# A change to a kernel

A Trainium2 kernel in raw Bass. Each change is traced through the code before it is run; then its result is given, and at the end why.

## The inputs

From the reference program:

~~~python
kernel_name = 'mk_conv_preact_d4_conv_nchw1024_r2_3c9fa2'
~~~

The reference program's inputs, by name, type and shape:

~~~text
x: float32 [8, 512, 32, 32]
L0_conv_conv_w: float32 [512, 537]
L0_conv_conv_b: float32 [512]
L1_conv_in_proj_w: float32 [1536, 512]
L1_conv_in_proj_b: float32 [1536]
L1_conv_dw_w: float32 [512, 1, 3]
L1_conv_dw_b: float32 [512]
L1_conv_dbc_w: float32 [34, 512]
L1_conv_dbc_b: float32 [34]
L1_conv_A_log: float32 [2, 8]
L1_conv_Dparam: float32 [2]
L1_conv_mobius: float32 [2, 4]
L1_conv_out_proj_w: float32 [512, 512]
L1_conv_out_proj_b: float32 [512]
L2_conv_weight: float32 [512, 512]
L2_conv_bias: float32 [512, 1]
L3_conv_weight: float32 [512, 512]
L3_conv_bias: float32 [512, 1]
~~~

## The kernel

This version passes the check below. Parts that the changes do not touch are left out, as marked.

~~~python
from contextlib import ExitStack
import numpy as np
import concourse.bass as bass
from concourse import mybir
F32, F16, I32 = mybir.dt.float32, mybir.dt.float16, mybir.dt.int32
ALU, ACT, AX = mybir.AluOpType, mybir.ActivationFunctionType, mybir.AxisListType
P = 128
B, C, H, W = 8, 512, 32, 32
N = H * W
KC = C // P
HALF = 512
NT = N // P
S, HEADS = 8, 2
# ... lines 14 to 18 left out
TAPS = 25
ROWS_T = P // W
WIN = 2 * P
PITCH = WIN + 4
EPS = 1e-5
REACH = 2 * W + 2
# ... lines 25 to 71 left out
def build(nc, d):
    at, packed = constants()
    with ExitStack() as ctx:
# ... lines 75 to 78 left out
        w_hi = {"L0": sb("w0_hi", [P, KC, C], F16), "in": sb("win_hi", [P, KC, 3 * C], F16),
                "L2": sb("w2_hi", [P, KC, C], F16), "L3": sb("w3_hi", [P, KC, C], F16)}
        w_lo = {"L0": sb("w0_lo", [P, KC, C], F16), "in": sb("win_lo", [P, KC, 3 * C], F16),
                "L2": sb("w2_lo", [P, KC, C], F16), "L3": sb("w3_lo", [P, KC, C], F16)}
# ... lines 83 to 89 left out
        ident, upto, after, same8, after8 = map(const, ("ident", "upto", "after", "same8", "after8"))
        x = sb("x", [P, KC, N])
        x_next = sb("x_next", [P, KC, N])
# ... lines 93 to 117 left out
        norm_row = sb("norm_row", [NT, P])[:, :]
        zero_pad = sb("zero_pad", [2, REACH])[:, :]
        def pair(t):
            v = t[:, 0:KC * N].bitcast(F16).rearrange("p (a k n) -> p a k n", a=2, k=KC)
            return v[:, 0], v[:, 1]
        even_hi, even_lo = pair(even)
        odd_hi, odd_lo = pair(odd)
        conv_in = even[:, 0:KC * (N + 2)].rearrange("p (b n) -> p b n", b=KC)
        conv_out = res[:, 2:4, :]
        yscan = even[:, 0:KC * N].rearrange("p (h c d) -> p h c d", h=HEADS, c=NT)
# ... lines 128 to 130 left out
        gram = rows[:, 0:NT * PITCH].rearrange("p (t w) -> p t w", t=NT)
        near = rows[:, NT * PITCH:NT * (PITCH + 2 * REACH + 1)].rearrange("p (t j) -> p t j", t=NT)
        near_shifts = bass.AP(near.tensor, near.offset, [list(near.ap[0]), [2 * REACH + 1, NT], [W, 5], [1, 5]])
        factors = rows[:, NT * (PITCH + 2 * REACH + 1):NT * (PITCH + 2 * REACH + 1) + 2 * NT * TAPS] \
            .rearrange("p (a t k) -> p a t k", a=2, t=NT)
        corr_tok = work2[:, 3 * HALF:3 * HALF + NT * TAPS].rearrange("p (t k) -> p t k", t=NT)
        corr3 = work[:, N:N + NT * 96].rearrange("p (t a k) -> p t a k", t=NT, a=3)
        xn = x_next[:, :, :].rearrange("p k n -> p (k n)")
        pfac, qfac, pT, qT = (xn[:, a * N:(a + 1) * N] for a in range(4))
        mmat = work[:, 0:N]
        diag = work[:, N:2 * N]
        normed = work[:, :].rearrange("p (b n) -> p b n", b=4)
        tmp = work2[:, 0:3 * HALF].rearrange("p (b n) -> p b n", b=3)
        hst = work2[:, :].rearrange("p (c d) -> p c d", c=7)
        bdbc_sb = sb("bdbc_sb", [P, HEADS * J])
# ... lines 146 to 157 stand in the diff
        d_scan = [nc.dram_tensor(f"d_scan{h}", (N, ROW), F32, kind="Internal").ap() for h in range(HEADS)]
        d_score = nc.dram_tensor("d_score", (P, HEADS * NT), F32, kind="Internal").ap()
        d_y = [nc.dram_tensor(f"d_y{h}", (N, DH), F32, kind="Internal").ap() for h in range(HEADS)]
        B0, BIN, BCONV, BOUT, BL2, BL3, TAP, WMAX, SCL, INV = 0, 4, 16, 20, 24, 28, 32, 44, 48, 52
        WI = {"L0": 0, "in": 1, "L2": 2, "L3": 3}
        names = """w_in_L0 w_in_in w_in_L2 w_in_L3 w_hi_L0 w_hi_in w_hi_L2 w_hi_L3 w_lo_L0 w_lo_in w_lo_rest
# ... lines 164 to 170 stand in the diff
            yt_mm y_gate y_res silu2 half_in""".split()
        s = {n: sem(n) for n in names}
        per = dict(x_in=16 * KC, x_out=16 * KC, gn_raw=36, first_raw=12, first_stat=4, first_sum=1, first_step=4, first_rstd=1, first_bias=1,
# ... lines 174 to 181 stand in the diff
                   fac_8=5 * HEADS, fac_diag=HEADS, fac_tp=4 * HEADS, fac_ptq=4 * HEADS, mm_m=2 * HEADS,
                   m_ev=2 * HEADS, dh_mm=4 * HEADS, h_st=7 * HEADS, y_mm=4 * HEADS, y_ev=4 * HEADS,
                   y_out0=16, y_out1=16, y_in0=16 * NT, y_in1=16 * NT, yt_mm=KC, y_gate=2 * KC, y_res=2 * KC, silu2=8)
        CMP_STEPS = 3 * NT + 2 * NT - 2 + 1
        SCORES = 5 + 2 * 14
        primed = {"x_out": 16}
        def wait(eng, name, i, n):
            if n or name in primed:
# ... lines 190 to 201 stand in the diff
            eng.tensor_tensor(x[:, o, c], src[:, o, c], tmp[:, u % 3, :], ALU.add).then_inc(s[added(u)[0]], 1)
        def split_n(g, n):
            return 8 * g + n + 1
        def in_unit_at(q):
# ... lines 206 to 208 left out
        wsrc = {"L0": (d["w0t"], C), "in": (d["wint"], 3 * C), "L2": (d["w2t"], C), "L3": (d["w3t"], C)}
        flat = lambda t: t[:, :, :].rearrange("p k n -> p (k n)")
        stage = {"L0": flat(x)[:, 0:KC * C], "L2": flat(res)[:, KC * C:2 * KC * C], "L3": odd[:, 0:KC * C]}
        in_stage = [flat(gate)[:, 0:3 * C], flat(gate)[:, 3 * C:6 * C], flat(res)[:, 0:3 * C], flat(x)[:, 5 * C:8 * C]]
        wchunks = {}
        for name in ("L0", "L2", "L3"):
# ... lines 215 to 217 left out
        score_rows = (odd[:, KC * C:KC * C + HEADS * N], xn[:, 0:HEADS * N])
        cmp_room = (rows[:, 0:N + 2 * P], xn[:, HEADS * N:(HEADS + 1) * N + 2 * P])
# ... lines 220 to 225 left out
        def _(eng):
            def weights(name):
                src, n = wsrc[name]
                for k, v in wchunks[name]:
                    eng.dma_start(v, src[k * P:(k + 1) * P, :]).then_inc(s["w_in_" + name], 16)
            weights("L0")
            eng.wait_ge(s["pad_zero"], 1)
            eng.dma_start(bass.AP(d_norm.tensor, d_norm.offset, [[N + REACH, 2], [1, REACH]]), zero_pad).then_inc(s["pad_out"], 16)
            eng.wait_ge(s["pad_out"], 16)
# ... lines 235 to 237 left out
            for k in range(KC):
                eng.dma_start(x_next[:, k, :], d["x"][0, k * P:(k + 1) * P, :]).then_inc(s["x_in"], 16)
            weights("in")
            weights("L2")
            weights("L3")
            eng.dma_start(w_dbc[:, :, :], d["wdbct"].rearrange("(k p) o -> p k o", p=P)).then_inc(s["par_in"], 16)
            eng.dma_start(w_out[:, :, :], d["woutt"].rearrange("(k p) o -> p k o", p=P)).then_inc(s["par_in"], 16)
# ... lines 245 to 265 stand in the diff
                    eng.dma_start(rows4[:, h], d_scan[h].rearrange("(c p) r -> p c r", p=P)).then_inc(s[f"scanrows{h}"], 16)
                for h in range(HEADS):
                    wait(eng, "y_ev", i, 4 * (h + 1))
                    eng.dma_start(d_y[h].rearrange("(c p) r -> p c r", p=P), yscan[:, h]).then_inc(s[f"y_out{h}"], 16)
                if not last:
                    wait(eng, "y_mm", i, 4 * HEADS)
                    for k in range(KC):
                        eng.dma_start(x_next[:, k, :], d["x"][bass.ds(i + 1, 1), k * P:(k + 1) * P, :].rearrange("a p n -> (a p) n")).then_inc(s["x_in"], 16)
                for k in range(KC):
                    wait(eng, added(28 + k)[0], i, added(28 + k)[1])
                    eng.dma_start(d["out"][bass.ds(i, 1), k * P:(k + 1) * P, :].rearrange("a p n -> (a p) n"), x[:, k, :]).then_inc(s["x_out"], 16)
# ... lines 277 to 280 left out
            eng.wait_ge(s["x_out"], B * per["x_out"] + primed["x_out"])
        @block.gpsimd
        def _(eng):
            eng.sem_inc(s["x_out"], primed["x_out"])
            eng.memset(corr_stage, 0.0).then_inc(s["w_corrz"], 1)
            eng.memset(zero_pad, 0.0).then_inc(s["pad_zero"], 1)
# ... lines 287 to 296 left out
            def image(i, last):
                first = isinstance(i, int) and i == 0
                eng.memset(gram[:, :, 0:2], 0.0).then_inc(s["gram_pad"], 1)
                eng.memset(gram[:, :, 2 + WIN:PITCH], 0.0).then_inc(s["gram_pad"], 1)
                eng.memset(gram[:, 0, 2:2 + 64], 0.0).then_inc(s["gram_pad"], 1)
                eng.memset(gram[:, NT - 1, 2 + WIN - 64:2 + WIN], 0.0).then_inc(s["gram_pad"], 1)
                wait(eng, "gn_split", i, 8)
                eng.nop(nofuse=True)
                eng.memset(corr3[:, :, :, TAPS:], 0.0).then_inc(s["gram_pad"], 1)
                wait(eng, "norm_max", i, 1)
                eng.tensor_tensor(square[:, 1, :], square[:, 0, :], minus_half.broadcast_to([P, NT]), ALU.pow).then_inc(s["norm_pow"], 1)
                if first:
# ... lines 309 to 316 stand in the diff
                eng.memset(conv_in[:, :, 0:N + 2:N + 1], 0.0).then_inc(s["conv_pad"], 1)
                wait(eng, "row_ready", i, 1)
                wait(eng, "tok_ev", i, KC)
                eng.nop(nofuse=True)
                for h in range(HEADS):
                    if first:
                        eng.wait_ge(s["p_rank"], h + 1)
                        eng.nop(nofuse=True)
                    for t in range(NT):
                        eng.indirect_dma_start(d_scan[h], bass.IndirectOffsetOnAxis(ap=rank[:, h, t:t + 1], axis=0),
# ... lines 327 to 334 left out
                def gather(h):
# ... lines 336 to 338 left out
                    for t in range(NT):
                        eng.indirect_dma_start(ytok[h][:, t, :], None, d_y[h],
                                               bass.IndirectOffsetOnAxis(ap=rank[:, h, t:t + 1], axis=0)).then_inc(s[f"y_in{h}"], 16)
# ... lines 342 to 345 left out
                for u in range(8, 12):
                    add(eng, i, u, x, 32)
# ... lines 348 to 360 left out
        def _(eng):
# ... lines 362 to 377 left out
            scale = lambda name: par[:, SCL + WI[name]:SCL + WI[name] + 1]
            eng.wait_ge(s["w_scl"], 4)
            for k, v in wchunks["L0"]:
                act(w_hi["L0"][:, k, :], v, ACT.Copy, scale=scale("L0")).then_inc(s["w_hi_L0"], 1)
            for r in range(3):
                act(w_corr[32 * r:32 * r + 32, :], corr_stage[32 * r:32 * r + 32, :], ACT.Copy, scale=par[32 * r:32 * r + 32, SCL:SCL + 1]).then_inc(s["w_hi_L0"], 1)
            eng.wait_ge(s["score_out"], 16)
            eng.dma_start(score_rows[0], d_score.rearrange("p q -> (p q)").unsqueeze(0).broadcast_to([P, HEADS * N])).then_inc(s["score_in"], 16)
# ... lines 386 to 390 left out
            def hi(i, g, n, src):
# ... lines 392 to 401 left out
                if g == 3 and n == 0:
                    wait(eng, "gemm_done", i, 32)
                stat = st if g else st_next
                act(dst[:, k, c], src[:, k, c], ACT.Identity, bias=stat[:, k, 5:6], scale=stat[:, k, 4:5]).then_inc(s["gn_hi"], 1)
            def evac_res(i, u, base, bias, inv, func):
                half, o = divmod(u % 8, KC)
                wait(eng, "gemm_done", i, base + u % 8 + 1)
                if u >= 3:
                    wait(eng, added(u - 3)[0], i, added(u - 3)[1])
                bank = bank_of[base + u % 8]
                act(tmp[:, u % 3, :], ps[bank][:, :], func, bias=par[:, bias + o:bias + o + 1],
                    scale=inv).then_inc(s["gemm_evac"], 1)
            def inv(name):
                return par[:, INV + WI[name]:INV + WI[name] + 1]
            def evac_unit(i, q):
                part, half, o = in_unit_at(q)
                wait(eng, "gemm_done", i, 8 + q + 1)
# ... lines 419 to 424 left out
                act(dst, ps[bank_of[8 + q]][:, :], ACT.Silu, bias=par[:, col:col + 1], scale=inv("in")).then_inc(s["gemm_evac"], 1)
                if part == 1:
                    wait(eng, "gemm_evac", i, 8 + q + 1)
                    act(dst, dst, ACT.Silu).then_inc(s["silu2"], 1)
            for n in range(2 * KC):
                hi(0, 0, n, x_next)
            def late_weights():
                eng.wait_ge(s["w_scl"], 8)
                for n, (k, v) in enumerate(wchunks["in"]):
                    act(v, v, ACT.Copy, scale=scale("in")).then_inc(s["w_sc_in"], 1)
                    eng.wait_ge(s["w_sc_in"], n + 1)
                    act(w_hi["in"][:, k, :], v, ACT.Copy).then_inc(s["w_hi_in"], 1)
# ... lines 437 to 444 stand in the diff
                for n in range(3, 8):
# ... lines 446 to 457 stand in the diff
                    if q >= 5:
                        conv_silu(i, q - 5)
                fill = iter(range(8, 24))
# ... lines 461 to 471 left out
                act(sm[:, 4, :], sm[:, 3, :], ACT.Exp, scale=-1.0).then_inc(s["sp_act"], 1)
# ... lines 473 to 476 left out
                for h in range(HEADS):
                    wait(eng, "fac_mm", i, 2 * h + 2)
                    act(gam[32 * h:32 * h + 8, :], ps[7][32 * h:32 * h + 8, 320:328], ACT.Exp,
                        scale=par[32 * h:32 * h + 8, 60:61]).then_inc(s["fac_gam"], 1)
# ... lines 481 to 484 left out
                    for half in range(2):
                        wait(eng, "fac_tp", i, 4 * h + half + 1)
                        act(pT[:, half * HALF:(half + 1) * HALF], ps[3 + half][:, :], ACT.Copy,
                            scale=const("keep")[:, h:h + 1]).then_inc(s["fac_ptq"], 1)
                    for half in range(2):
                        wait(eng, "fac_tp", i, 4 * h + half + 3)
                        act(qT[:, half * HALF:(half + 1) * HALF], ps[5 + half][:, :], ACT.Copy).then_inc(s["fac_ptq"], 1)
                    filler(1 + h)
                    for j in range(4):
                        wait(eng, "y_mm", i, 4 * h + j + 1)
                        act(yscan[:, h, 2 * j:2 * j + 2, :], ps[3 + j % 2][:, :].rearrange("p (c d) -> p c d", c=2),
                            ACT.Copy).then_inc(s["y_ev"], 1)
                evacs(i, 8, 32, BOUT, 1.0, ACT.Silu)
                evacs(i, 16, 40, BL2, inv("L2"), ACT.Identity)
                for u in range(8):
                    evac_res(i, 24 + u, 48, BL3, inv("L3"), ACT.Identity)
                    if not last and 3 <= u < 7:
                        if u == 3:
                            wait(eng, "gemm_done", i, 48)
# ... lines 504 to 510 stand in the diff
            def tok_evac(i, k):
                wait(eng, "tok_mm", i, k + 1)
                for half in range(2):
                    ins = act(rows4[:, k // 2, 4 * half:4 * half + 4, (k % 2) * P:(k % 2) * P + P],
                              ps[tok_banks[k % 2][half]][:, :].rearrange("p (t c) -> p t c", t=4), ACT.Copy)
# ... lines 516 to 521 left out
        def _(eng):
# ... lines 523 to 570 left out
            def maxima(name, views, col):
                eng.wait_ge(s["w_in_" + name], 16 * len(views) if name != "L0" else 16 * (KC + 3))
# ... lines 573 to 575 left out
            def scales(first, n, rnd):
                eng.wait_ge(s["w_maxt"], rnd + 1)
                eng.tensor_reduce(par[0:n, 62:63], ps[7][0:n, 0:P], AX.X, ALU.max).then_inc(s["w_maxr"], 1)
# ... lines 579 to 583 left out
                eng.tensor_copy(par[:, SCL + first:SCL + first + n], ps[7][:, 0:n]).then_inc(s["w_scl"], 1)
# ... lines 585 to 587 left out
                TS(invs, scl, float(14 << 23), float(-(13 << 23)), ALU.max, ALU.add).then_inc(s["w_scl"], 1)
                eng.wait_ge(s["w_scl"], 4 * rnd + 3)
                TS(scl, invs, -1.0, float(254 << 23), ALU.mult, ALU.add).then_inc(s["w_scl"], 1)
# ... lines 591 to 598 left out
            for n, (k, v) in enumerate(wchunks["L0"]):
                eng.wait_ge(s["w_hi_L0"], n + 1)
                low("L0", k, v).then_inc(s["w_lo_L0"], 1)
# ... lines 602 to 606 left out
            def gn_stats(i, g, k, half, src):
                b, _, raw, _ = stats_of(g)
                if g == 0:
                    eng.wait_ge(s["x_in"], (i + 1) * per["x_in"])
# ... lines 611 to 613 left out
                eng.bn_stats(b[:, k, half, :], src[:, k, half * HALF:(half + 1) * HALF]).then_inc(s[raw], 1)
            def gn_a(i, g, k, src):
# ... lines 616 to 622 left out
                STT(st[:, k, 1:2], st[:, k, 0:1], st[:, k, 0:1], st[:, k, 1:2],
                    ALU.mult, ALU.add).then_inc(s["gn_stat" if g else "first_stat"], 1)
            def gn_b(i, g, k):
                q = 4 * (g - 1) + k
                wait(eng, "gn_sum", i, q + 1)
# ... lines 628 to 632 left out
                TS(st[:, k, 3:4], st[:, k, 2:3], -1.0, EPS, ALU.mult, ALU.add).then_inc(s["gn_var"], 1)
            def gn_c(i, g, n, src):
# ... lines 635 to 643 left out
                if half == 1:
                    wait(eng, "gn_split", i, split_n(g, n - 4))
                TS(normed[:, n % 4, :], src[:, k, half * HALF:(half + 1) * HALF], st[:, k, 4:5], st[:, k, 5:6],
                   ALU.mult, ALU.add).then_inc(s["gn_norm"], 1)
            def gn_d(i, g, n):
# ... lines 649 to 653 left out
                TT(los[:, k, c], normed[:, n % 4, :], his[:, k, c], ALU.subtract).then_inc(s["gn_split"], 1)
            def second_halves(i, g, src):
                gn_c(i, g, 4, src)
                for n in range(5, 8):
# ... lines 658 to 668 stand in the diff
                        gn_b(i, g, k - 1)
                    add(eng, i, 8 * stg + 4 + k, src, base)
                    if k:
                        gn_c(i, g, k - 1, x)
                    gn_a(i, g, k, x)
                    if k:
                        gn_d(i, g, k - 1)
                gn_b(i, g, 3)
                gn_c(i, g, 3, x)
                gn_d(i, g, 3)
                if between:
                    between()
                second_halves(i, g, x)
            def first_stats(i):
                for k in range(KC):
                    gn_stats(i, 0, k, 0, x_next)
            def first_moments(i):
                for k in range(KC):
                    gn_a(i, 0, k, x_next)
            def first_variance(i):
                mean, second, square, var = (st_next[:, :, j] for j in range(4))
                wait(eng, "first_sum", i, 1)
                eng.tensor_copy(st_next[:, :, 0:2], first_ps.rearrange("p (k a) -> p k a", k=KC)).then_inc(s["first_step"], 1)
                wait(eng, "first_step", i, 1)
                TT(square, mean, mean, ALU.mult).then_inc(s["first_step"], 1)
                wait(eng, "first_step", i, 2)
                TT(square, second, square, ALU.subtract).then_inc(s["first_step"], 1)
                wait(eng, "first_step", i, 3)
                TS(var, square, EPS, None, ALU.add).then_inc(s["first_step"], 1)
            def first_norm(i):
                wait(eng, "first_rstd", i, 1)
                STT(st_next[:, :, 5], st_next[:, :, 0], -1.0, st_next[:, :, 4], ALU.mult, ALU.mult).then_inc(s["first_bias"], 1)
                gn_c(i, 0, 0, x_next)
# ... lines 702 to 729 left out
            def count_ranks(h):
# ... lines 731 to 738 left out
                for t in range(NT):
# ... lines 740 to 753 left out
                    STT(cmp_tile[:, 1, :], tile, own, cmp_tile[:, 0, :], ALU.is_lt, ALU.add).then_inc(s["p_count"], 1)
                    c += 1
                    eng.wait_ge(s["p_count"], c)
                    eng.tensor_reduce(counts[:, 2, q:q + 1], cmp_tile[:, 1, :], AX.X, ALU.add).then_inc(s["p_count"], 1)
# ... lines 758 to 760 left out
                eng.tensor_reduce(own, counts[:, :, NT * h:NT * h + NT].rearrange("p a q -> p q a"), AX.X, ALU.add).then_inc(s["p_count"], 1)
# ... lines 762 to 764 left out
            def image(i, last):
                first = isinstance(i, int) and i == 0
                def diagonal_of(t):
                    wait(eng, "gram_ev", i, t + 1)
                    eng.tensor_tensor_reduce(work[:, t * P:(t + 1) * P], gram[:, t, 2 + 64:2 + 64 + P], ident, 1.0, 0.0,
                                             ALU.mult, ALU.add, square[:, 0, t:t + 1]).then_inc(s["gram_d"], 1)
                for t in range(NT):
                    a, z = (64 if t == 0 else 0), (WIN - 64 if t == NT - 1 else WIN)
                    wait(eng, "gram_mm", i, (t | 1) + 1)
                    eng.tensor_copy(gram[:, t, 2 + a:2 + z], gram_ps(t)[:, a:z]).then_inc(s["gram_ev"], 1)
# ... lines 775 to 777 left out
                wait(eng, "gram_d", i, NT)
                TS(square[:, 0, :], square[:, 0, :], 1e-24, None, ALU.max).then_inc(s["norm_max"], 1)
                wait(eng, "norm_t", i, 1)
                eng.tensor_copy(norm_row, ps[7][0:NT, 0:P]).then_inc(s["norm_row"], 1)
                if first:
                    late_scales()
                    late_lows()
                wait(eng, "norm_in", i, 16)
                TT(factors[:, 0].rearrange("p t (r c) -> p t r c", r=5),
                   near_shifts,
                   const("inside").rearrange("p (t r c) -> p t r c", t=NT, r=5), ALU.mult).then_inc(s["norm_m"], 1)
                wait(eng, "norm_m", i, 1)
                TT(factors[:, 1], factors[:, 0], near[:, :, REACH:REACH + 1].broadcast_to([P, NT, TAPS]),
                   ALU.mult).then_inc(s["norm_m"], 1)
                wait(eng, "norm_m", i, 2)
                wait(eng, "gram_in", i, 16 * NT)
                TT(corr3[:, :, :, 0:TAPS], corr_tok.unsqueeze(2).broadcast_to([P, NT, 3, TAPS]),
                   factors[:, 1].unsqueeze(2).broadcast_to([P, NT, 3, TAPS]), ALU.mult).then_inc(s["corr_msk"], 1)
                for half in range(2):
                    wait(eng, "corr_cp", i, half + 1)
                    c = slice(half * HALF, (half + 1) * HALF)
                    TT(corr[32:64, c], ps[7][32:64, :], corr[32:64, c], ALU.subtract).then_inc(s["corr_lo"], 1)
                if first:
                    count_ranks(0)
                adds_norm(i, 0, x_next, 0)
                for k in range(KC):
                    wait(eng, "gemm_evac", i, 8 + 4 + k + 1)
                    wait(eng, "conv_pad", i, 1)
                    if k >= 2:
                        wait(eng, "tok_mm", i, k - 1)
                    src, dst = conv_in[:, k, :], conv_out[:, k % 2, :]
                    w = [par[:, TAP + 3 * k + j:TAP + 3 * k + j + 1] for j in range(3)]
                    TS(dst, src[:, 1:N + 1], w[1], par[:, BCONV + k:BCONV + k + 1], ALU.mult, ALU.add).then_inc(s["conv_mac"], 1)
                    wait(eng, "conv_mac", i, 3 * k + 1)
                    STT(dst, src[:, 0:N], w[0], dst, ALU.mult, ALU.add).then_inc(s["conv_mac"], 1)
                    wait(eng, "conv_mac", i, 3 * k + 2)
                    STT(dst, src[:, 2:N + 2], w[2], dst, ALU.mult, ALU.add).then_inc(s["conv_mac"], 1)
                wait(eng, "dbc_mm", i, 1)
                dbc = rows4[:, :, :, DH:ROW]
                for h in range(HEADS):
                    ins = TT(rows4[:, h, :, DH:ROW], ps[0][:, 0:NT * HEADS * J].rearrange("p (t h j) -> p h t j", t=NT, h=HEADS)[:, h],
                             bdbc_sb[:, h * J:(h + 1) * J].unsqueeze(1).broadcast_to([P, NT, J]), ALU.add)
# ... lines 820 to 825 left out
                TS(v(5), v(4), 1.0, None, ALU.add).then_inc(s["sp_dve"], 1)
                wait(eng, "sp_dve", i, 2)
                TS(v(7), v(5), -1.0, None, ALU.add).then_inc(s["sp_dve"], 1)
# ... lines 829 to 832 left out
                TT(v(7), v(7), v(3), ALU.add).then_inc(s["sp_dve"], 1)
                TT(v(6), v(6), v(3), ALU.add).then_inc(s["sp_dve"], 1)
# ... lines 835 to 840 left out
                STT(z, z, 0.0, v(6), ALU.max, ALU.add).then_inc(s["sp_dve"], 1)
# ... lines 842 to 845 left out
                ins.then_inc(s["row_ready"], 1)
                if first:
                    count_ranks(1)
# ... lines 849 to 854 stand in the diff
                    for half in range(2):
                        c = slice(half * HALF, (half + 1) * HALF)
                        TT(gate[:, k, c], ps[yt_banks[k][half]][:, :], gate[:, k, c], ALU.mult).then_inc(s["y_gate"], 1)
                        wait(eng, "y_gate", i, 2 * k + half + 1)
                        TT(gate[:, k, c], gate[:, k, c], res[:, k, c], ALU.add).then_inc(s["y_res"], 1)
                if last:
# ... lines 861 to 868 stand in the diff
                dt, wgt, cst_c = r[:, :, DH], r[:, :, DH + 1:DH + 1 + S], r[:, :, DH + 1 + S:ROW]
                wait(eng, f"scanrows{h}", i, 16)
                wait(eng, "fac_mm", i, 2 * h)
# ... lines 872 to 884 left out
                for n, (dst, lo, cols) in enumerate(((pfac, 0, P), (qfac, P, P), (arg8[:, :, :].rearrange("p a s -> p (a s)"), 2 * P, 64))):
                    TT(dst.rearrange("p (c s) -> p c s", s=S), ps[7][:, lo:lo + cols].unsqueeze(2).broadcast_to([P, cols, S]),
# ... lines 887 to 895 left out
                TT(arg8[:, :, :], ps[0][:, :].rearrange("p (a s) -> p a s", s=S), arg8[:, :, :], ALU.mult).then_inc(s["fac_8"], 1)
# ... lines 897 to 900 left out
                eng.tensor_reduce(md8[:, :], arg8[:, :, :], AX.X, ALU.add).then_inc(s["fac_8"], 1)
# ... lines 902 to 905 left out
                TT(m8, m8, deq8[:, h, :].unsqueeze(1).broadcast_to([P, NT, T8]), ALU.add).then_inc(s["fac_8"], 1)
                hp = slice(32 * h, 32 * h + 8)
                for c in range(NT - 1):
# ... lines 909 to 912 left out
                    else:
                        wait(eng, "h_st", i, 7 * h + c)
                        STT(hst[hp, c, :], hst[hp, c - 1, :], gam[hp, c:c + 1], inc, ALU.mult, ALU.add).then_inc(s["h_st"], 1)
                wait(eng, "fac_diag", i, h + 1)
                for half in range(2):
                    wait(eng, "mm_m", i, 2 * h + half + 1)
                    c = slice(half * HALF, (half + 1) * HALF)
                    TT(mmat[:, c], ps[3 + half][:, :], diag[:, c], ALU.add).then_inc(s["m_ev"], 1)
# ... lines 921 to 925 left out
        def _(eng):
# ... lines 927 to 929 left out
            def exchange(rnd, n):
                eng.wait_ge(s["w_maxc"], rnd + 1)
                eng.transpose(ps[7][0:n, 0:P], par[:, WMAX:WMAX + n], ident).then_inc(s["w_maxt"], 1)
                eng.wait_ge(s["w_maxr"], 2 * rnd + 2)
                mm(ps[7][:, 0:n], const("ones")[0:n, :], par[0:n, WMAX:WMAX + n], True, True).then_inc(s["w_maxb"], 1)
            exchange(0, 1)
            eng.wait_ge(s["w_scl"], 1)
            def gn_sum(i, g, k):
                wait(eng, "gn_stat", i, 4 * (g - 1) + k + 1)
                if k:
                    wait(eng, "gn_got", i, 4 * (g - 1) + k)
                if g == 2 and k == 0:
                    wait(eng, "gemm_evac", i, 36)
                mm(gn_ps, const("group_mean"), st[:, k, 0:2], True, True).then_inc(s["gn_sum"], 1)
# ... lines 944 to 946 left out
            def passes(wname, his, los, o, half, k, bank, start, stop):
# ... lines 948 to 950 left out
                for n, (w, v) in enumerate(a):
                    ins = mm(ps[bank][:, :], w[:, k, oc], v[:, k, c], start and n == 0, stop and n == 2)
                return ins
            def behind(i, g, base, ready, part, others=None):
                for k in range(KC):
                    ready(k)
                    for u in range(4):
                        if k == 0:
                            wait(eng, "gemm_evac", i, bank_free[base + u])
# ... lines 960 to 968 stand in the diff
            first_sum(0)
            def image(i, last):
                first = isinstance(i, int) and i == 0
                wait(eng, "gn_split", i, 8)
                for t in range(NT):
                    a, z = (64 if t == 0 else 0), (WIN - 64 if t == NT - 1 else WIN)
                    tok, win = slice(t * P, (t + 1) * P), slice(t * P - 64 + a, t * P - 64 + z)
                    for k in range(KC):
                        for n, (l, r) in enumerate(((even_hi, even_hi), (even_hi, even_lo), (even_lo, even_hi))):
                            ins = mm(gram_ps(t)[:, a:z], l[:, k, tok], r[:, k, win], k == 0 and n == 0, k == KC - 1 and n == 2)
                    ins.then_inc(s["gram_mm"], 1)
                eng.wait_ge(s["w_lo_L0"], KC + 1)
                def main(u, chunks=range(KC)):
                    half, o = divmod(u, KC)
                    for k in chunks:
                        passes("L0", even_hi, even_lo, o, half, k, bank_of[u], k == 0, False)
                def corr_part(u):
                    half, o = divmod(u, KC)
                    mm(ps[bank_of[u]][:, :], w_corr[0:96, o * P:(o + 1) * P], corr[0:96, half * HALF:(half + 1) * HALF],
                       False, True).then_inc(s["gemm_done"], 1)
                def shifts_to_rows(half):
                    for t in range(4):
# ... lines 991 to 996 stand in the diff
                eng.transpose(ps[7][0:NT, 0:P], square[:, 1, :], ident).then_inc(s["norm_t"], 1)
                main(1, (2, 3))
                if first:
                    wait(eng, "norm_row", i, 1)
                    exchange(1, 3)
                main(2)
                wait(eng, "gram_ev", i, NT)
                main(3)
                wait(eng, "norm_row", i, 1)
                wait(eng, "corr_msk", i, 1)
                wait(eng, "gram_pad", i, 5)
# ... lines 1008 to 1043 stand in the diff
                        in_unit(next(fill))
                def tokens(k):
                    wait(eng, "conv_act", i, k + 1)
                    if k == 0:
                        wait(eng, "gemm_evac", i, 16)
                    if k >= 2:
                        wait(eng, "tok_ev", i, k - 1)
                    for t in range(NT):
                        lhsT = conv_out[:, k % 2, t * P:(t + 1) * P]
                        ins = mm(ps[0][:, t * HEADS * J:(t + 1) * HEADS * J], lhsT, w_dbc[:, k, :],
# ... lines 1054 to 1056 left out
                    for t in range(NT):
                        ins = eng.transpose(ps[tok_banks[k % 2][t // 4]][:, (t % 4) * P:(t % 4 + 1) * P],
# ... lines 1059 to 1064 left out
                for h in range(HEADS):
# ... lines 1066 to 1069 left out
                    b7 = ps[7]
# ... lines 1071 to 1096 left out
                    for half in range(2):
                        wait(eng, "fac_ptq", i, 4 * h + (3 if half == 0 else 4))
                        for c in range(4 * half, 4 * half + 4):
                            ins = mm(ps[3 + half][:, (c % 4) * P:(c % 4 + 1) * P], pT[:, c * P:(c + 1) * P],
# ... lines 1101 to 1103 left out
                    for c in range(NT - 1):
                        if c >= 4 and c % 2 == 0:
                            wait(eng, "h_st", i, 7 * h + c - 2)
                        ins = mm(ps[dh_bank(c)][32 * h:32 * h + 8, (c % 2) * DH:(c % 2 + 1) * DH],
# ... lines 1108 to 1111 left out
                    for c in range(NT):
# ... lines 1113 to 1116 left out
                        out = ps[3 + j % 2][:, (c % 2) * DH:(c % 2 + 1) * DH]
# ... lines 1118 to 1123 left out
                def y_chunk(k):
                    if k == 0:
                        wait(eng, "y_ev", i, 4 * HEADS)
                        wait(eng, "h_st", i, 7 * HEADS)
# ... lines 1128 to 1134 stand in the diff
                    ins.then_inc(s["yt_mm"], 1)
                def out_part(u, k):
                    half, o = divmod(u, KC)
                    return mm(ps[bank_of[32 + u]][:, :], w_out[:, k, o * P:(o + 1) * P],
                              gate[:, k, half * HALF:(half + 1) * HALF], k == 0, k == KC - 1)
                def split_part(stg, u, k):
                    half, o = divmod(u, KC)
                    his, los = ((even_hi, even_lo), (odd_hi, odd_lo))[stg % 2]
                    return passes("L%d" % stg, his, los, o, half, k, bank_of[24 + 8 * stg + u], k == 0, k == KC - 1)
                def stage_gemm(stg, base, ready, part):
                    def next_sum():
# ... lines 1146 to 1171 stand in the diff
            image(B - 1, True)
    return nc
def kernel(**inputs):
    import concourse.bacc as bacc
# ... lines 1176 to 1181 left out
    arrays = {
        "x": g["x"].reshape(B, C, N),
# ... lines 1184 to 1203 left out
    d["out"] = nc.dram_tensor("out_x", (B, C, N), F32, kind="ExternalOutput").ap()
# ... lines 1205 to 1207 left out
~~~

## The check

Each version is built for the chip and then run in the instruction-level simulator with its race detector on. The run must end, and the outputs must be finite and agree with the reference within bounds. A version can fail by a data race, a semaphore race, a deadlock, NaN or inf, wrong values, a read of memory that it has not written, or a refusal by the build. The simulator fills memory that was never written with NaN and refuses most reads of bytes that still belong to an earlier tile.

## Change 1, to the kernel above

~~~diff
--- before.py
+++ after.py
@@ -146,12 +146,12 @@
         ps = [ctx.enter_context(nc.psum_tensor(f"bank{i}", [P, HALF], F32)) for i in range(8)]
         gn_ps = ps[7][:, 0:2]
         first_ps = ps[7][:, 0:2 * KC]
-        gram_ps = lambda t: ps[t // 2][:, (t % 2) * WIN:(t % 2 + 1) * WIN]
+        gram_ps = lambda t: ps[2 + t // 2][:, (t % 2) * WIN:(t % 2 + 1) * WIN]
         tok_banks = ((4, 5), (6, 3))
-        yt_banks = ((3, 4), (5, 6), (3, 4), (5, 6))
+        yt_banks = ((3, 4), (5, 6), (3, 4), (3, 4))
         dh_bank = lambda c: 5 + (c // 2) % 2
-        bank_of = ([4, 5, 6, 0, 1, 2, 3, 4] + [0, 1, 2, 3, 5, 6, 4, 0] + [1, 2] * 8
-                   + [0, 1, 2, 7, 3, 4, 5, 6] + [0, 1, 2, 3, 4, 5, 6, 0] + [1, 2, 3, 4, 5, 6, 0, 1])
+        bank_of = ([6, 0, 1, 2, 3, 4, 5, 6] + [0, 1, 2, 3, 4, 5, 6, 0] + [1, 2] * 8
+                   + [0, 1, 2, 7, 5, 6, 3, 4] + [0, 1, 2, 3, 4, 5, 6, 0] + [1, 2, 3, 4, 5, 6, 0, 1])
         bank_free = [max([p + 1 for p in range(n) if bank_of[p] == bank_of[n]], default=0) for n in range(56)]
         d_gram = nc.dram_tensor("d_gram", (NT, P, PITCH), F32, kind="Internal").ap()
         d_norm = nc.dram_tensor("d_norm", (1, N + 2 * REACH), F32, kind="Internal").ap()
@@ -164,7 +164,7 @@
             w_sc_in w_max w_maxc w_maxt w_maxr w_maxb w_scl w_corrz mob_in par_in cst_in score_out score_in
             p_abcd p_sqrt p_count p_zero a_neg p_score p_rank a_in a_exp
             x_in x_out gn_raw first_raw first_stat first_sum first_step first_rstd first_bias gn_stat gn_sum gn_got gn_var gn_neg gn_rstd gn_bias gn_hi gn_norm gn_split
-            pad_zero pad_out gram_mm gram_d norm_t norm_max norm_pow norm_row norm_out norm_in norm_m gram_ev gram_pad gram_out gram_in corr_msk corr_t corr_cp corr_lo
+            pad_zero pad_out gram_mm gram_d norm_t norm_max norm_pow norm_row norm_out norm_in norm_m gram_ev gram_pad gram_out0 gram_out1 gram_out2 gram_out3 gram_in corr_msk corr_t corr_cp corr_lo
             gemm_done gemm_evac res_pool res_dve
             conv_pad conv_mac conv_act tok_mm tok_ev dbc_mm sp_z sp_dve sp_act row_ready scattered0 scattered1 scanrows0 scanrows1
             fac_mv fac_mm fac_arg fac_exp fac_gam fac_pq fac_8 fac_diag fac_tp fac_ptq mm_m m_ev dh_mm h_st y_mm y_ev y_out0 y_out1 y_in0 y_in1
@@ -174,8 +174,8 @@
                    gn_stat=12, gn_sum=12, gn_got=12, gn_var=12, gn_neg=12, gn_rstd=12,
                    gn_bias=12, gn_hi=32, gn_norm=32, gn_split=32,
                    gram_mm=NT, gram_d=NT, norm_t=1, norm_max=1, norm_pow=1, norm_row=1, norm_out=16, norm_in=16, norm_m=2, gram_ev=NT,
-                   gram_pad=5, gram_out=16 * NT // 2, gram_in=16 * NT, corr_msk=1, corr_t=2, corr_cp=2, corr_lo=2,
-                   gemm_done=56, gemm_evac=56, res_pool=20, res_dve=12,
+                   gram_pad=5, gram_out0=16, gram_out1=16, gram_out2=16, gram_out3=16, gram_in=16 * NT, corr_msk=1, corr_t=2, corr_cp=2, corr_lo=2,
+                   gemm_done=56, gemm_evac=56, res_pool=16, res_dve=16,
                    conv_pad=1, conv_mac=3 * KC, conv_act=KC, tok_mm=KC, tok_ev=KC, dbc_mm=1, sp_z=2,
                    sp_dve=10, sp_act=2, row_ready=1, scattered0=16 * NT, scattered1=16 * NT, scanrows0=16, scanrows1=16,
                    fac_mv=8, fac_mm=2 * HEADS, fac_arg=3 * HEADS, fac_exp=3 * HEADS, fac_gam=HEADS, fac_pq=2 * HEADS,
@@ -190,12 +190,14 @@
                 eng.wait_ge(s[name], i * per[name] + n + primed.get(name, 0))
         def added(u):
             stg, v = divmod(u, 8)
+            if stg == 0:
+                return "res_dve", v + 1
             if stg == 3:
-                return "res_pool", 12 + v + 1
-            return ("res_pool", 4 * stg + v + 1) if v < 4 else ("res_dve", 4 * stg + v - 3)
+                return "res_pool", 8 + v + 1
+            return ("res_pool", 4 * (stg - 1) + v + 1) if v < 4 else ("res_dve", 8 + 4 * (stg - 1) + v - 3)
         def add(eng, i, u, src, base):
             half, o = divmod(u % 8, KC)
-            if u in (0, 4):
+            if u == 0:
                 wait(eng, "x_out", i, 0)
             wait(eng, "gemm_evac", i, base + u % 8 + 1)
             c = slice(half * HALF, (half + 1) * HALF)
@@ -245,21 +247,20 @@
             def image(i, last):
                 first = isinstance(i, int) and i == 0
                 wait(eng, "gram_pad", i, 5)
-                for t in range(0, NT, 2):
-                    wait(eng, "gram_ev", i, t + 2)
-                    eng.dma_start(d_gram[t:t + 2].rearrange("t p w -> p t w"), gram[:, t:t + 2, :]).then_inc(s["gram_out"], 16)
-                wait(eng, "norm_row", i, 1)
-                eng.dma_start(d_norm[0, REACH:REACH + N].rearrange("(t p) -> t p", t=NT), norm_row).then_inc(s["norm_out"], 16)
-                wait(eng, "norm_out", i, 16)
-                around = bass.AP(d_norm.tensor, d_norm.offset, [[1, P], [P, NT], [1, 2 * REACH + 1]])
-                eng.dma_start(near, around).then_inc(s["norm_in"], 16)
-                wait(eng, "gram_out", i, 16 * NT // 2)
-                for t in range(NT):
-                    band = bass.AP(d_gram.tensor, d_gram.offset + t * P * PITCH, [[PITCH + 1, P], [W, 5], [1, 5]])
-                    eng.dma_start(corr_tok[:, t, :].rearrange("p (r c) -> p r c", r=5), band).then_inc(s["gram_in"], 16)
+                def band_in(pair):
+                    wait(eng, f"gram_out{pair}", i, 16)
+                    for t in (2 * pair, 2 * pair + 1):
+                        band = bass.AP(d_gram.tensor, d_gram.offset + t * P * PITCH, [[PITCH + 1, P], [W, 5], [1, 5]])
+                        eng.dma_start(corr_tok[:, t, :].rearrange("p (r c) -> p r c", r=5), band).then_inc(s["gram_in"], 16)
+                for pair in range(NT // 2):
+                    wait(eng, "gram_ev", i, 2 * pair + 2)
+                    eng.dma_start(d_gram[2 * pair:2 * pair + 2].rearrange("t p w -> p t w"),
+                                  gram[:, 2 * pair:2 * pair + 2, :]).then_inc(s[f"gram_out{pair}"], 16)
+                    if pair:
+                        band_in(pair - 1)
+                band_in(NT // 2 - 1)
                 if first:
-                    for u in (3, 7):
-                        wait(eng, added(u)[0], i, added(u)[1])
+                    wait(eng, added(7)[0], i, added(7)[1])
                     eng.dma_start(score_rows[1], d_score.rearrange("p q -> (p q)").unsqueeze(0).broadcast_to([P, HEADS * N])).then_inc(s["score_in"], 16)
                 for h in range(HEADS):
                     wait(eng, f"scattered{h}", i, 16 * NT)
@@ -309,8 +310,6 @@
                     for n, (k, v) in enumerate(wchunks["in"]):
                         eng.wait_ge(s["w_hi_in"], n + 1)
                         eng.tensor_tensor(w_lo["in"][:, k, :], v, w_hi["in"][:, k, :], ALU.subtract).then_inc(s["w_lo_in"], 1)
-                for u in range(4):
-                    add(eng, i, u, x_next, 0)
                 rstd(i, 1)
                 wait(eng, "gemm_done", i, 8)
                 eng.nop(nofuse=True)
@@ -437,8 +436,8 @@
                 for name in ("L2", "L3"):
                     for k, v in wchunks[name]:
                         act(w_hi[name][:, k, :], v, ACT.Copy, scale=scale(name)).then_inc(s["w_hi_" + name], 1)
-            def evacs(i, u0, base, bias, scale, func):
-                for u in range(8):
+            def evacs(i, u0, base, bias, scale, func, start=0):
+                for u in range(start, 8):
                     evac_res(i, u0 + u, base, bias, scale, func)
                     if u >= 5:
                         hi(i, u0 // 8 + 1, u - 5, x)
@@ -446,12 +445,20 @@
                     hi(i, u0 // 8 + 1, n, x)
             def image(i, last):
                 first = isinstance(i, int) and i == 0
+                wait(eng, "norm_row", i, 1)
+                eng.dma_start(d_norm[0, REACH:REACH + N].rearrange("(t p) -> t p", t=NT), norm_row).then_inc(s["norm_out"], 16)
+                wait(eng, "norm_out", i, 16)
+                around = bass.AP(d_norm.tensor, d_norm.offset, [[1, P], [P, NT], [1, 2 * REACH + 1]])
+                eng.dma_start(near, around).then_inc(s["norm_in"], 16)
                 if first:
                     late_weights()
-                for half in range(2):
+                def shifts_copy(half):
                     wait(eng, "corr_t", i, half + 1)
                     act(corr[0:96, half * HALF:(half + 1) * HALF], ps[7][0:96, :], ACT.Copy).then_inc(s["corr_cp"], 1)
-                evacs(i, 0, 0, B0, inv("L0"), ACT.Relu)
+                shifts_copy(0)
+                evac_res(i, 0, 0, B0, inv("L0"), ACT.Relu)
+                shifts_copy(1)
+                evacs(i, 0, 0, B0, inv("L0"), ACT.Relu, 1)
                 wait(eng, "conv_pad", i, 1)
                 for q in range(8):
                     evac_unit(i, q)
@@ -504,7 +511,7 @@
                         hi(i + 1, 0, 2 * (u - 3), x_next)
                         hi(i + 1, 0, 2 * (u - 3) + 1, x_next)
                 if not last:
-                    wait(eng, "res_pool", i, 20)
+                    wait(eng, "res_pool", i, 16)
             def conv_silu(i, k):
                 wait(eng, "conv_mac", i, 3 * k + 3)
                 act(conv_out[:, k % 2, :], conv_out[:, k % 2, :], ACT.Silu).then_inc(s["conv_act"], 1)
@@ -658,11 +665,11 @@
                     gn_c(i, g, n, src)
                     gn_d(i, g, n - 1)
                 gn_d(i, g, 7)
-            def adds_norm(i, stg, src, base, before=None, between=None):
+            def adds_norm(i, stg, src, base, between=None):
                 g = stg + 1
-                if before:
-                    before()
                 for k in range(KC):
+                    if stg == 0:
+                        add(eng, i, k, src, base)
                     gn_stats(i, g, k, 0, x)
                 for k in range(KC):
                     if k:
@@ -849,6 +856,9 @@
                 for h in range(HEADS):
                     scan_vec(i, h)
                 for k in range(KC):
+                    if k == 2 and not last:
+                        first_stats(i + 1)
+                        first_moments(i + 1)
                     wait(eng, "yt_mm", i, k + 1)
                     wait(eng, "silu2", i, 8)
                     wait(eng, "gemm_evac", i, 32)
@@ -861,8 +871,8 @@
                     adds_norm(i, 1, x, 32)
                     adds_norm(i, 2, x, 40)
                 else:
-                    adds_norm(i, 1, x, 32, before=lambda: first_stats(i + 1))
-                    adds_norm(i, 2, x, 40, before=lambda: first_moments(i + 1), between=lambda: first_variance(i + 1))
+                    adds_norm(i, 1, x, 32)
+                    adds_norm(i, 2, x, 40, between=lambda: first_variance(i + 1))
                     first_norm(i + 1)
             def scan_vec(i, h):
                 r = rows4[:, h]
@@ -960,9 +970,11 @@
                         ins = part(u, k)
                         if k == KC - 1:
                             ins.then_inc(s["gemm_done"], 1)
-                        if g is not None and (u, k) == (0, 0):
+                        if g == 1 and (u, k) == (0, 0):
+                            gn_sum(i, g, 1)
+                        if g is not None and (u, k) == ((3, 0) if g == 1 else (0, 0)):
                             gn_sum(i, g, 2)
-                        if g is not None and (u, k) == (0, 1):
+                        if g is not None and (u, k) == ((2, 1) if g == 1 else (0, 1)):
                             gn_sum(i, g, 3)
                         if others and (u, k) == (2, 2):
                             others()
@@ -991,6 +1003,8 @@
                         ins = eng.transpose(ps[7][0:96, t * P:(t + 1) * P],
                                             corr3[:, 4 * half + t].rearrange("p a k -> p (a k)"), ident)
                     ins.then_inc(s["corr_t"], 1)
+                if not first:
+                    eng.wait_ge(s["gemm_evac"], i * per["gemm_evac"])
                 main(0)
                 main(1, (0, 1))
                 wait(eng, "norm_pow", i, 1)
@@ -1008,36 +1022,35 @@
                 shifts_to_rows(0)
                 main(4)
                 wait(eng, "corr_lo", i, 1)
-                for u in range(4):
+                corr_part(0)
+                shifts_to_rows(1)
+                for u in (1, 2, 3):
                     corr_part(u)
-                shifts_to_rows(1)
                 main(5)
                 wait(eng, "corr_lo", i, 2)
                 corr_part(4)
                 corr_part(5)
-                main(6, (0,))
-                gn_sum(i, 1, 0)
-                main(6, (1, 2, 3))
+                main(6)
                 corr_part(6)
                 wait(eng, "gemm_evac", i, bank_free[7])
-                main(7, (0,))
-                gn_sum(i, 1, 1)
-                main(7, (1, 2, 3))
+                main(7, (0, 1))
+                gn_sum(i, 1, 0)
+                main(7, (2, 3))
                 corr_part(7)
                 def in_part(q, k):
                     part, half, o = in_unit_at(q)
                     col = (0, 2, 1)[part] * KC + o
                     return passes("in", odd_hi, odd_lo, col, half, k, bank_of[8 + q], k == 0, k == KC - 1)
-                def in_unit(q):
+                def in_unit(q, ready=lambda k: None):
                     wait(eng, "gemm_evac", i, bank_free[8 + q])
                     for k in range(KC):
+                        ready(k)
                         ins = in_part(q, k)
                     ins.then_inc(s["gemm_done"], 1)
                 eng.wait_ge(s["w_lo_in"], KC)
                 behind(i, 1, 8, lambda k: wait(eng, "gn_split", i, split_n(1, k)), in_part)
-                wait(eng, "gn_split", i, split_n(1, 7))
                 for q in range(4, 8):
-                    in_unit(q)
+                    in_unit(q, lambda k: wait(eng, "gn_split", i, split_n(1, 4 + k)) if q == 4 else None)
                 fill = iter(range(8, 24))
                 def filler(n):
                     for _ in range(n):
@@ -1128,7 +1141,7 @@
                     if k % 2 == 0:
                         wait(eng, f"y_in{k // 2}", i, 16 * NT)
                     if k >= 2:
-                        wait(eng, "y_gate", i, 2 * (k - 1))
+                        wait(eng, "y_gate", i, (2, 6)[k - 2])
                     for t in range(NT):
                         ins = eng.transpose(ps[yt_banks[k][t // 4]][:, (t % 4) * P:(t % 4 + 1) * P],
                                             ytok[k // 2][:, t, (k % 2) * P:(k % 2 + 1) * P], ident)
@@ -1146,26 +1159,35 @@
                         wait(eng, "gn_got", i, 12)
                         first_sum(i + 1)
                     behind(i, stg if stg > 1 else None, base, ready, part, next_sum if stg == 3 and not last else None)
-                    ready(7)
                     for u in range(4, 8):
                         wait(eng, "gemm_evac", i, bank_free[base + u])
-                        for k in range(KC):
+                        for k in range(2 if stg == 1 and u < 6 else 0, KC):
+                            if u == 4:
+                                ready(4 + k)
                             ins = part(u, k)
                             if k == 0 and stg < 3 and u >= 6:
                                 gn_sum(i, stg + 1, u - 6)
                         ins.then_inc(s["gemm_done"], 1)
                 def y_ready(n):
-                    if n in (0, 2):
-                        y_chunk(n)
-                        y_chunk(n + 1)
-                    wait(eng, "y_res", i, 2 * n + 1 if n < KC else 2 * KC)
+                    if n == 0:
+                        y_chunk(0)
+                        y_chunk(1)
+                    if n == 2:
+                        wait(eng, "y_res", i, 4)
+                        for u in (4, 5):
+                            out_part(u, 0)
+                            out_part(u, 1)
+                        y_chunk(2)
+                    if n == 3:
+                        y_chunk(3)
+                    wait(eng, "y_res", i, 2 * n + 1 if n < KC else 2 * (n - KC) + 2)
                 eng.wait_ge(s["par_in"], 16 * 10)
                 stage_gemm(1, 32, y_ready, out_part)
                 eng.wait_ge(s["w_lo_rest"], 2 * KC)
                 stage_gemm(2, 40, lambda n: wait(eng, "gn_split", i, split_n(2, n)), lambda u, k: split_part(2, u, k))
                 stage_gemm(3, 48, lambda n: wait(eng, "gn_split", i, split_n(3, n)), lambda u, k: split_part(3, u, k))
                 if not last:
-                    wait(eng, "gemm_evac", i, 56)
+                    wait(eng, "gemm_evac", i, 53)
             image(0, False)
             with eng.Fori(1, B - 1) as i:
                 image(i, False)
~~~

### Trace

**Step 1. Inventory.**
- `gram_ps` moves from banks 0-3 to 2-5. `yt_banks[3]` becomes (3,4). `bank_of` is new for L0, in and out.
- `gram_out` splits into four semaphores. `res_pool` goes 20→16 and `res_dve` 12→16; `added` is rewritten; the `x_out` wait in `add` stays only at u=0.
- Sync: `band_in(pair)` is interleaved, the d_norm/near DMAs leave, and the score DMA waits only `added(7)`.
- Pool: adds 0..3 are removed.
- Scalar: the two norm DMAs arrive, `shifts_copy` is split around evac 0, `evacs` gets `start`, and the end wait becomes 16.
- Vector: adds 0..3 arrive in `adds_norm`, `before` is dropped, and `first_stats`/`first_moments` move to k==2 of the gate loop.
- PE: `gn_sum` positions, a `gemm_evac` wait before `main(0)`, corr_part order, per-k ready in `in_unit` and `stage_gemm`, `y_ready`, early out parts, end wait 53.

**Step 2. Counters.** Vector now adds u=0..7 (`res_dve` 1..8), 12..15 (8+0+1..4 = 9..12) and 20..23 (13..16). Pool adds 8..11 (1..4), 16..19 (5..8) and 24..31 (9..16). Both totals are 16 and match `per` and the scalar wait.

**Step 3. Banks across images.** The L3 units 48..52 use banks 1,2,3,4,5. PE leaves the image at `gemm_evac` 53, so the next gram in banks 2..5 meets evacuated banks. Units 53..55 hold 6,0,1. `main(0)` uses 6, `main(1)` 0 and `main(2)` 1, all behind `i * per["gemm_evac"]`. `main(3)` (bank 2) follows `gram_ev` NT. `main(7)` reuses bank 6 behind `bank_free[7]` = 1. These hold.

**Step 4. Corr order.** PE runs shifts(0), waits `corr_lo` 1, runs corr_part(0), then shifts(1) into bank 7. Vector's `corr_lo` 1 followed `corr_cp` 1, so both readers of bank 7 are done. Scalar evacuates unit 0 at `gemm_done` 1, then copies at `corr_t` 2. Parts 4 and 5 wait `corr_lo` 2. There is no cycle.

**Step 5. gn_sum for g=1.** Sum 0 in `main(7)` needs add 4, evac 5 and unit 4, whose corr_part(4) is already issued. `behind` starts at `gn_split` 9. That needs `gn_d(0)`, which follows `gn_a(1)` and add 5 but not sum 1. Sum 1 comes after (0,0) and sum 2 after (3,0); sum 2 needs add 6 and evac 7, already computed. Sum 3 at (2,1) needs add 7, whose unit is finished. There is no deadlock. `in_unit(4)` waits 13..16 for k=0..3, one chunk each.

**Step 6. Output stage.** y_chunk(2) waits `y_gate` 2, which frees banks 3,4 of chunk 0. y_chunk(3) waits 6, so chunk 2 has been read. Before them, parts (4,0),(4,1),(5,0),(5,1) go to banks 5,6 after `y_res` 4, so chunk 1 has left those banks and gate chunks 0,1 are complete. Units 4 and 5 then run k=2,3 after `y_res` 6 and 8. The accumulation starts with k==0 once, and no other start touches banks 5 or 6. Units 6 and 7 take banks 3,4 after `y_res` 8. This closes.

**Step 7. Moved statistics.** At k==2 the vector waits for the next `x_in`. Sync issues those loads after `y_mm` 8, with no need of later gates. x_next's scan contents have been consumed by then. The order of `first_raw` increments is unchanged.

**Step 8. Norm DMAs on scalar.** Does anything order the d_norm pads before `near`? Sync waits `pad_out` 16 before it issues the x loads; vector waits `x_in`, and norm_row descends from that. The chain reaches scalar. Vector's wait on `norm_in` protects norm_row and d_norm against the next image. The Trainium skill's DMA page wants the completion semaphore between dependent DMAs, and `norm_out` 16 is waited.

**Step 9. Gram DMAs.** Each pair semaphore receives 16 once per image and is waited at 16 before its two bands are read. The d_gram writes of the next image follow vector's `gram_in` wait through the next `gram_ev`.

**Step 10. Adds 0..3 move from Pool to Vector.** What did Pool's program order protect? In the first image Pool runs, for each `wchunks["in"]`, `eng.tensor_tensor(w_lo["in"][:, k, :], v, w_hi["in"][:, k, :], ALU.subtract)`, and then used to run the four adds. The staging list is `in_stage = [..., flat(x)[:, 5 * C:8 * C]]`, so the fourth chunk lives in x columns 2560..4095. Add u writes `x[:, o, c]`:
- u=0: 0..511
- u=1: 1024..1535
- u=2: 2048..2559
- u=3: 3072..3583, inside the staged weights.

Adds 6 and 7 also fall in that range (2560..3071, 3584..4095). Formerly vector reached them after statistics on chunks 0..3 written by Pool, which came after Pool's subtraction.

**Step 11. Is there another wait?** Vector add 3 waits `x_out` (at u=0) and `gemm_evac` 4. Scalar's evacuations follow `late_weights()` in program order, so the scaling and w_hi reads of v are ordered. Scalar does not wait for `w_lo_in`. PE waits `eng.wait_ge(s["w_lo_in"], KC)` only before `behind(i, 1, ...)`, after the eight L0 units, of which the evacuation of the first four enables add 3. The corr path passes through gram_pad, norm_pow, gram_in, corr_t and corr_cp; Pool's share there is issued before the subtraction. Sync gives no wait on it either. `added(0..3)` now names `res_dve`, so the statistics no longer refer to Pool.

The bodies of late_lows and part of count_ranks are left out; the printed calls concern L2/L3 and the ranks, and no printed line there waits `w_lo_in`. Pool's read of the fourth stage and vector's write of x columns 3072..3583 are therefore unordered on the printed lines. The architecture page states that engines run independently and synchronise only through semaphores.

**Step 12. Effect.** count_ranks(0) is long, so Pool may in fact finish first and the values could be right. A race detector works from order rather than luck. If the overwrite came early, the low part of the "in" weights would be wrong.

**Step 13. Remaining places.** The score DMA into xn waits `res_dve` 8, which covers all eight x_next adds. Pool's first x write, u=8, waits `gemm_evac` 33; scalar had waited `added(5)` by then, so x_out and adds 0..5 are ordered before it. The tmp slots wait `added(u-3)`.

**Step 14. Weighing.** Counts, banks and queues hold. The one fault is the lost Pool order between the w_lo["in"] subtraction and the x adds in image 0, met at add 3. The forecast is a data race on x, with the unprinted helper bodies as the main doubt.

Verdict before the run: it fails with a data race (chance of passing: 27 in 100).

### Result

The version failed with a data race.

~~~text
RaceCondition: Single-core race (core 0)
WRITE(x) without proper synchronization with prior op READ(x) which is Pool instruction #19, but this WRITE is only synchronized with Pool instructions through #15.
Prior Instruction I-299 :  PL TensorTensor wait:S[w_hi_in]>=4 out=[dt.float16@win_lo_set+4608:[[6144, 128], [1, 1536]]] in=[dt.float32@x_set+2560:[[4096, 128], [1, 1536]], dt.float16@win_hi_set+4608:[[6144, 128], [1, 1536]]] op=AluOpType.subtract  update:S[w_lo_in]++1
Current Instruction I-2473 : DVE TensorTensor wait:S[gemm_evac]>=4 out=[dt.float32@x_set+3072:[[4096, 128], [1, 512]]] in=[dt.float32@x_next_set+3072:[[4096, 128], [1, 512]], dt.float32@work2_set:[[1792, 128], [1, 512]]] op=AluOpType.add  update:S[res_dve]++1
~~~

## Trying a fix

Steps 10 and 11 found this fault. Pool instruction #19, I-299, reads x from column 2560 for 1536 columns; Vector's I-2473 writes columns 3072 to 3583. Its `gemm_evac` 4 orders Vector only through Pool's #15. One repair is for Vector to wait `w_lo_in` at `KC` before add 3, which also covers adds 6 and 7.

~~~diff
--- before.py
+++ after.py
@@ -807,4 +807,5 @@
                 if first:
                     count_ranks(0)
+                    eng.wait_ge(s["w_lo_in"], KC)
                 adds_norm(i, 0, x_next, 0)
                 for k in range(KC):
~~~

Four Pool subtractions raise `w_lo_in` to `KC`, so every staged read precedes all of Vector's x adds in image 0. They need `w_hi_in` from `late_weights()`, which needs none of these adds, so no printed line closes a cycle. Later images inherit the order. No count or space changes. The remaining risk is a second fault hidden behind this early stop, among the moved banks, statistics and output parts or in left-out helper bodies. Chance of passing: 76 in 100.

The patched version passed the check.

The run confirms that Vector's wait on `w_lo_in` removes the race in the simulator, and that no second fault stops the check; the patched version was not run on a chip. The patch cures the fault and keeps the adds on Vector. It gives up the overlap of adds 0..2 with Pool's last subtractions, since only adds 3, 6 and 7 touch the x columns that Pool's last subtraction reads. A wait in image 0 directly before add 3 would also do (not run).

## Why change 1 failed

The rule that decides the case is on the architecture page of the Trainium skill: each engine has its own instruction stream, and engines synchronise only through semaphores. A wait on Scalar's evacuations orders Scalar's reads of the staged weights, not Pool's.

Before the change, adds 0..3 stood after the subtractions in Pool's own queue. The `res_pool` counts carried that order to Vector's adds 6 and 7: in `evac_res`, Scalar waits `added(u - 3)`, then `res_pool` 4 for unit 6, and Vector's add 6 waits `gemm_evac` 7.

A chip has the same hazard: an early write would spoil the low part of the "in" weights. `count_ranks(0)` may usually hide it by its length (not run).

The trace in hindsight. The forecast of the trace was right. Steps 10 and 11 decided it, and both hold: the first found the shared columns, the second found no `w_lo_in` wait before the adds.

Step 10's account of the earlier protection goes through the statistics, whose wait in `gn_stats` is not printed; the printed wait in `evac_res` gives the same order. Step 11 left open the bodies of `late_lows` and `count_ranks`. The message settles that neither supplied the order. The pass of the patched version supports steps 2 to 9 and 13 in the simulator only. The early overwrite in step 12 is not run on a chip.

To carry over. When work moves from one engine's queue to another, list the instructions of the old queue that touch the same bytes, where one of the two writes, including one-time weight staging in a reused buffer. Then find the chain of semaphore waits that now orders each of them.
